# A change to a kernel

A Trainium2 kernel in raw Bass. Each change is traced through the code before it is run; then its result is given, and at the end why.

## The kernel

This version passes the check below. Parts that the changes do not touch are left out, as marked.

~~~python
from contextlib import ExitStack
import numpy as np
import concourse.bass as bass
from concourse import mybir
ALU = mybir.AluOpType
ACT = mybir.ActivationFunctionType
F32 = mybir.dt.float32
BF16 = mybir.dt.bfloat16
I32 = mybir.dt.int32
AX_X = mybir.AxisListType.X
P = 128
HALF = 4
W4 = HALF * P
HP = P // 2
QP = P // 4
# ... lines 16 to 22 stand in the diff
MB = 4
LAGB = 3
# ... lines 25 to 27 left out
def nth(i, part=1, of=1):
    return of * i + part
def build(nc, x, wqkv, wba, wo, ln1, ln2, w1, b1, w2, b2, gate_t, ecb, wd, sh_gu, sh_down,
          c_ident, c_incl, c_after, c_level, c_eye, c_restart, c_slot, out):
    B, T, D = x.shape
    H = wo.shape[1]
    F = w1.shape[1]
    FB = F // P
    E = gate_t.shape[1]
    I = HP
    EG = E // NG
    HALVES = H // HALF
    STEPS = T // P
    TILES = B * STEPS
    GROUPS = TILES * HALVES
    CHUNKS = TILES // CHUNK
# ... lines 44 to 64 left out
    with ExitStack() as ctx:
        def sb(name, shape, dt=F32):
            return ctx.enter_context(nc.sbuf_tensor(name, shape, dt))
        def ps(name):
            return ctx.enter_context(nc.psum_tensor(name, [P, W4], F32))
        def dram(name, shape, dt=F32):
            return nc.dram_tensor(name, shape, dt, kind="Internal").ap()
# ... lines 72 to 84 left out
        ident = sb("ident", [P, P])
        incl = sb("incl", [P, P])
        after = sb("after", [P, P])
        level = sb("level", [P, P])
# ... lines 89 to 96 stand in the diff
        xn = sb("xn", [P, TILES, P])
        stat = sb("stat", [P, TILES, 6])
# ... lines 99 to 102 left out
        beta = sb("beta", [P, TILES, H])
        la = sb("la", [P, TILES, H])
        dec = sb("dec", [P, 3, TILES, H])
# ... lines 106 to 111 stand in the diff
        place = [0]
        def here(n):
            at = place[0]
            place[0] += n
            assert place[0] <= REGION, place[0]
            return region[:, at:at + n]
        n0 = here(2 * CHUNK * P).rearrange("p (a j d) -> p a j d", a=2, j=CHUNK)
        xnT = here(CHUNK * P).rearrange("p (j d) -> p j d", j=CHUNK)
        nTc = here(CHUNK * P).rearrange("p (j d) -> p j d", j=CHUNK)
        place[0] = KEEP
# ... lines 122 to 127 stand in the diff
        sfc = here(NT * E).rearrange("p (t e) -> p t e", t=NT)
        gmx = here(NT * NG).rearrange("p (t e) -> p t e", t=NT)
# ... lines 130 to 157 left out
        row = sb("row", [P, TILES, TOPK], I32)
# ... lines 159 to 183 left out
        qk = sb("qk", [P, 2, 2, W4])
        ssq = sb("ssq", [P, 2 * HALF])
        rn = sb("rn", [P, 3, 2 * HALF])
# ... lines 187 to 201 stand in the diff
        blkP = sb("blkP", [NQ, BASE, BASE])
        base = sb("base", [P, 2, HALVES, HALF, P])
        blocks_dram = dram("blocks_scratch", (NK, H, BASE, BASE))
        inverted_dram = dram("inverted_scratch", (NK, 2 * H, BASE * BASE))
        Wt = sb("Wt", [P, 2, W4])
        Tm = sb("Tm", [P, W4])
        Qm = sb("Qm", [P, W4])
        S = sb("S", [P, B, H, P])
        R = sb("R", [P, W4])
        U = sb("U", [P, W4])
        OT = sb("OT", [P, 2, W4])
# ... lines 213 to 224 left out
        psA = [ps("psA0"), ps("psA1")]
        psB = [ps("psB0"), ps("psB1")]
# ... lines 227 to 229 left out
        psLM = [psM, psL]
        Z0 = CHUNK * E
        def sem(name):
            return ctx.enter_context(nc.semaphore(name))
# ... lines 234 to 236 left out
        constants_ready = sem("constants_ready")
        passed = sem("passed")
        x_in = [sem(f"x_in{k}") for k in range(CHUNKS)]
# ... lines 240 to 286 left out
        kdec_ready = sem("kdec_ready")
# ... lines 288 to 307 stand in the diff
        W_done = sem("W_done")
        T_ready = sem("T_ready")
        W_ready = sem("W_ready")
# ... lines 311 to 365 left out
        def heads(t, n=HALF):
            return t.rearrange("p (h d) -> p h d", h=n)
        def along(t, n):
            return t.unsqueeze(len(t.shape)).to_broadcast([*t.shape, n])
        def across(t, n):
            return t.unsqueeze(1).to_broadcast([t.shape[0], n, t.shape[1]])
        def tile(s):
            return s // 2
# ... lines 374 to 382 left out
        def alive(s, total=GROUPS):
            return 0 <= s < total
# ... lines 385 to 393 left out
        def _(sp):
# ... lines 395 to 401 left out
                sp.dma_start(nT[:, t % 4, :], nT_dram[t]).then_inc(nT_in[t % 4], 16)
# ... lines 403 to 415 stand in the diff
                    sp.dma_start(blocks_dram[k].rearrange("h j i -> j h i"),
                                 MA[c, r:r + 2, :, 0, c].rearrange("j g h i -> j (g h) i")).then_inc(blocks_out, 16)
# ... lines 418 to 420 left out
            def inverses_in_place(t):
                sp.wait_ge(block_steps, nth(t, 2 * BASE, 2 * BASE))
                for a in range(2):
                    sp.dma_start(inverted_dram[:, a * H:(a + 1) * H, :],
# ... lines 425 to 431 stand in the diff
                                 inverted_dram[k].rearrange("n (j i) -> j n i", j=BASE)).then_inc(base_ready, 16)
# ... lines 433 to 490 left out
            for c in range(1, CHUNKS):
# ... lines 492 to 494 left out
            sp.dma_start(b2_sb[:], b2.partition_broadcast(P)).then_inc(weights, 16)
            sp.dma_start(ecb_sb[:], ecb.partition_broadcast(P)).then_inc(weights, 16)
            spill_nT(0)
# ... lines 498 to 504 stand in the diff
                t = tile(s - 2)
# ... lines 506 to 510 left out
                for f in finals_at(s - 2):
# ... lines 512 to 517 stand in the diff
                    if q is not None:
                        load_experts(q)
# ... lines 520 to 523 left out
                if s + 1 < CHUNKS:
                    spill_nT(s + 1)
                if s == min(3, CHUNKS):
                    sp.wait_ge(n0_turned, CHUNKS)
                    sp.wait_ge(logits_done, CHUNKS)
                    sp.wait_ge(nT_out, 16 * CHUNKS)
# ... lines 530 to 535 left out
                    load_rows(nb)
                if qa is not None:
# ... lines 538 to 543 stand in the diff
                    store_s(ft)
                for f in finals_at(s + 1):
# ... lines 546 to 553 left out
        def _(pe):
            def chunk_T(c):
# ... lines 556 to 559 left out
                for j in range(CHUNK):
                    last = nc.tensor.transpose(psB[j // HALF][:, (j % HALF) * P:(j % HALF + 1) * P], xn[:, c * CHUNK + j, :], ident[:])
                last.then_inc(xn_turned, 1)
                for j in range(CHUNK):
                    last = nc.tensor.transpose(psC[j // HALF][:, (j % HALF) * P:(j % HALF + 1) * P], n0[:, c % 2, j, :], ident[:])
                last.then_inc(n0_turned, 1)
# ... lines 566 to 572 stand in the diff
                last.then_inc(logits_done, 1)
                pe.wait_ge(nTc_ready, nth(c, 2, 2))
                for j in range(CHUNK):
                    last = nc.tensor.matmul(bank[:, Z0 + j * NZ:Z0 + (j + 1) * NZ], nTc[:, j, :], wba_sb[:], start=True, stop=True)
                last.then_inc(z_done, 1)
            def cum(c):
                pe.wait_ge(logalpha_ready, nth(c))
                bank = psLM[c % 2]
                n = CHUNK * H
                rhs = la[:, c * CHUNK:(c + 1) * CHUNK, :].rearrange("p t h -> p (t h)")
                nc.tensor.matmul(bank[:, Z0:Z0 + n], ones[:], rhs, start=True, stop=True)
                nc.tensor.matmul(bank[:, Z0 + 2 * n:Z0 + 3 * n], incl[:], rhs, start=True, stop=True)
# ... lines 585 to 591 stand in the diff
                nc.tensor.matmul(psM[:, 0:E], onesb[:], chosen[:, 17 + TILES - 1, :], start=False, stop=True).then_inc(counts_done, 1)
            def ranks(hh):
# ... lines 594 to 599 left out
                nc.tensor.matmul(psM[:, 0:NT * E], earlier[:], chosen[:, 17 + hh * NT:17 + (hh + 1) * NT, :].rearrange("p t e -> p (t e)"),
                                 start=False, stop=True).then_inc(ranks_done, 1)
            def begin():
                pe.wait_ge(early_weights, n_early)
                pe.wait_ge(constants_ready, 2)
# ... lines 605 to 608 left out
            def project(s, what, bank):
                half = s % 2
                return nc.tensor.matmul(psA[bank][:], nT[:, tile(s) % 4, :],
                                        wqkv_sb[:, what, half * W4:(half + 1) * W4], start=True, stop=True)
            def project_qk(s):
                pe.wait_ge(nT_in[tile(s) % 4], nth(tile(s) // 4, 16, 16))
                if alive(s - 1):
                    pe.wait_ge(MA_ready, nth(s - 1, 1, 2))
                project(s, 0, 0).then_inc(q_done, 1)
                if alive(s - 1):
                    pe.wait_ge(MA_ready, nth(s - 1, 2, 2))
# ... lines 620 to 623 left out
            def turn_hat(which, bank):
                for h in range(HALF):
                    last = nc.tensor.transpose(psA[bank][:, h * P:(h + 1) * P], hat[:, which, h * P:(h + 1) * P], ident[:])
                return last
            def turn_kq(s):
                pe.wait_ge(hats_ready, nth(s, 1, 2))
                pe.wait_ge(k_ready, nth(s))
                turn_hat(0, 1).then_inc(k_turned, 1)
# ... lines 632 to 649 stand in the diff
                    nc.tensor.matmul(psA[part][:, j * 2 * P:j * 2 * P + P], kT[:, r, c], kT[:, r, c], start=True, stop=True)
                    last = nc.tensor.matmul(psA[part][:, j * 2 * P + P:(j + 1) * 2 * P], kT[:, r, c], qT[:, c], start=True, stop=True)
                last.then_inc(products_done, 1)
            def first_P(s):
                pe.wait_ge(base_ready, nth(tile(s), 16 * NK, 16 * NK))
                if alive(s - 1):
                    pe.wait_ge(W_ready, nth(s - 1, NW, NW))
                for h in range(HALF):
                    last = nc.tensor.matmul(psB[0][:, h * P:(h + 1) * P], MA[:, s % 4, h, 0, :], base[:, 0, s % 2, h, :], start=True, stop=True)
                last.then_inc(P_done, 1)
            def first_T(s):
# ... lines 661 to 664 left out
                last.then_inc(T_done, 1)
            def second_P(s):
                pe.wait_ge(T_ready, nth(s, 1, 2))
# ... lines 668 to 673 left out
            def second_T(s):
                pe.wait_ge(Q_ready, nth(s, 2, NL))
                pe.wait_ge(W_ready, nth(s, 1, NW))
# ... lines 677 to 681 left out
                last.then_inc(T_done, 1)
            def last_P(s):
                pe.wait_ge(T_ready, nth(s, 2, 2))
                pe.sem_inc(passed, 1)
# ... lines 686 to 689 left out
            def last_W(s):
                pe.wait_ge(Q_ready, nth(s, NL, NL))
                pe.wait_ge(W_ready, nth(s, NW - 1, NW))
                pe.sem_inc(passed, 1)
# ... lines 694 to 708 left out
            def rec_U(s):
                pe.wait_ge(R_ready, nth(s))
                pe.wait_ge(W_ready, nth(s, NW, NW))
# ... lines 712 to 792 left out
            def fin_T(t):
                pe.wait_ge(h0_ready, nth(t))
                nc.tensor.transpose(psL[:, 384:512], h0[:], ident[:]).then_inc(h0_turned, 1)
# ... lines 796 to 808 left out
            for s in range(NSLOTS):
# ... lines 810 to 878 left out
                if qb is not None:
# ... lines 880 to 887 stand in the diff
                    last_W(bs)
# ... lines 889 to 897 left out
        def _(act):
            def use_exp_and_ln():
                act.preload_act_table_set("natural_log_exp_and_others")
# ... lines 901 to 909 left out
            def chunk_nT(c):
# ... lines 911 to 914 left out
                for k in range(2):
                    nc.scalar.activation(nTc[:, k * HALF:(k + 1) * HALF, :], heads(psC[k][:]), ACT.Identity,
                                         bias=ln1_sb[:, 1:2], scale=ln1_sb[:, 0:1]).then_inc(nTc_ready, 1)
# ... lines 918 to 926 left out
            def zero_rows(part, of):
                act.wait_ge(zeros_ready, 1)
                for i in range(part * ZEROS // of, (part + 1) * ZEROS // of):
                    act.dma_start(xs_dram[i * ZR:(i + 1) * ZR, :].rearrange("(p n) d -> p (n d)", p=P), zeros).then_inc(zeroed, 16)
            def gate_exps(c):
# ... lines 932 to 934 left out
                nc.scalar.activation(ez, zm, ACT.Exp, scale=-1.0).then_inc(expz_ready, 1)
                act.wait_ge(clamped, nth(c))
                sc = scores[:, c * CHUNK:(c + 1) * CHUNK, :]
# ... lines 938 to 943 stand in the diff
                bank = psLM[c % 2]
                n = CHUNK * H
                ts = slice(c * CHUNK, (c + 1) * CHUNK)
                nc.scalar.activation(dec[:, 0:2, ts, :], bank[:, Z0 + 2 * n:Z0 + 4 * n].rearrange("p (j t h) -> p j t h", j=2, t=CHUNK),
                                     ACT.Exp, scale=-1.0).then_inc(decays_ready, 1)
                nc.scalar.activation(dec[:, 2, ts, :], bank[:, Z0:Z0 + n].rearrange("p (t h) -> p t h", t=CHUNK), ACT.Exp, scale=-1.0).then_inc(decays_ready, 1)
# ... lines 950 to 955 stand in the diff
                if alive(s - 2):
                    act.wait_ge(hats_ready, nth(s - 2, 2, 2))
                nc.scalar.activation(qk[:, p, 0, :], psA[0][:], ACT.Silu).then_inc(q_ready, 1)
# ... lines 959 to 961 left out
                nc.scalar.activation(qk[:, p, 1, :], psA[1][:], ACT.Silu).then_inc(k_ready, 1)
# ... lines 963 to 968 left out
            def silu_v(s):
# ... lines 970 to 972 left out
                nc.scalar.activation(v[:, s % 4, :], psA[0][:], ACT.Silu).then_inc(v_ready, 1)
            def copy_kT(s):
                act.wait_ge(k_turned, nth(s))
# ... lines 976 to 988 stand in the diff
                               psB[0][0:HP, HALF * HP:W4].rearrange("p (h d) -> p h d", h=HALF)).then_inc(W_ready, 1)
# ... lines 990 to 994 left out
            def rec_OT(s):
# ... lines 996 to 998 left out
                nc.scalar.copy(OT[:, s % 2, :], psC[0][:]).then_inc(OT_ready, 1)
            def moe_xT(q):
                act.wait_ge(xs_turned, nth(q))
                nc.scalar.copy(xsT.rearrange("p j d -> p (j d)"), psM[:]).then_inc(xsT_ready, 1)
            def moe_silu(q):
                act.wait_ge(gu_done, nth(q))
                nc.scalar.activation(sgl, heads(psM[:])[:, :, 0:I], ACT.Silu).then_inc(sgl_ready, 1)
            def moe_y(q):
# ... lines 1007 to 1009 left out
                nc.scalar.copy(ey[:, q % 2].rearrange("p j d -> p (j d)"), psM[:]).then_inc(ey_ready, 1)
            def shared_xT(p):
                act.wait_ge(shx_turned, nth(p))
                nc.scalar.copy(shx[:].rearrange("p j d -> p (j d)"), psM[:, 0:2 * P]).then_inc(shx_ready, 1)
# ... lines 1014 to 1016 left out
            def shared_y(p):
# ... lines 1018 to 1020 left out
                nc.scalar.copy(shy[:].rearrange("p j d -> p (j d)"), psM[:, 0:2 * P]).then_inc(shy_ready, 1)
            def fin_gelu(t):
# ... lines 1023 to 1025 left out
                for k in range(FB):
                    nc.scalar.activation(gel[:, k, :], psL[:, k * P:(k + 1) * P], ACT.Gelu,
                                         bias=b1_sb[:, k:k + 1]).then_inc(gelu_ready, 1)
# ... lines 1029 to 1034 left out
            for s in range(NSLOTS):
# ... lines 1036 to 1067 left out
                    moe_xT(qb)
                if c:
# ... lines 1070 to 1077 stand in the diff
                    decay_exps(s - 1)
                if s + 2 < CHUNKS:
                    chunk_n0(s + 2)
                if s < 2:
                    zero_rows(s, 2)
# ... lines 1083 to 1091 left out
        def _(dve):
            def begin():
                nc.vector.memset(ones[:], 1.0)
# ... lines 1095 to 1103 stand in the diff
                chunk_xn(0)
                nc.vector.memset(zeros, 0.0).then_inc(zeros_ready, 1)
                if CHUNKS > 1:
                    chunk_xn(1)
                chunk_xnT(0)
                chunk_clamp(0)
# ... lines 1110 to 1115 stand in the diff
                dve.wait_ge(x_in[c], 32)
                for j in range(CHUNK):
# ... lines 1118 to 1123 left out
            def chunk_xn(c):
                dve.wait_ge(rstd_ready, nth(c, 2, 6))
                for j in range(CHUNK):
                    t = c * CHUNK + j
                    nc.vector.tensor_scalar(xn[:, t, :], xn[:, t, :], mv[:, t, 0:1], r1[:, t:t + 1],
                                            ALU.subtract, ALU.mult).then_inc(xn_ready, 1)
            def chunk_xnT(c):
# ... lines 1131 to 1133 left out
                for k in range(2):
                    nc.vector.tensor_copy(xnT[:, k * HALF:(k + 1) * HALF, :], heads(psB[k][:])).then_inc(xnT_ready, 1)
            def chunk_clamp(c):
                bank = psLM[c % 2]
# ... lines 1138 to 1142 left out
                nc.vector.tensor_scalar(nz, zp[:, :, H:NZ], -1.0, 0.0, ALU.mult, ALU.max).then_inc(z_ready, 1)
                nc.vector.tensor_scalar(zm[:, :, 0:H], zp[:, :, 0:H], -80.0, None, ALU.max).then_inc(z_ready, 1)
                dve.wait_ge(z_ready, nth(c, 2, 3))
                nc.vector.scalar_tensor_tensor(zm[:, :, H:NZ], nz, 2.0, zp[:, :, H:NZ], ALU.mult, ALU.add).then_inc(z_ready, 1)
                nc.vector.tensor_scalar(scores[:, c * CHUNK:(c + 1) * CHUNK, :].rearrange("p t e -> p (t e)"), bank[:, 0:Z0],
                                        -80.0, None, ALU.max).then_inc(clamped, 1)
            def gates(c):
                dve.wait_ge(expz_ready, nth(c))
                nc.vector.tensor_scalar(ez, ez, 1.0, None, ALU.add).then_inc(sigmoid_ready, 1)
                dve.wait_ge(sigmoid_ready, nth(c, 1, 2))
                nc.vector.reciprocal(beta[:, c * CHUNK:(c + 1) * CHUNK, :], ez[:, :, 0:H]).then_inc(sigmoid_ready, 1)
            def gates_end(c):
# ... lines 1155 to 1160 stand in the diff
                    ins.then_inc(routed, 1)
                    done[0] += 1
                    dve.wait_ge(routed, done[0])
                def choose(val, thr, k, n, m, mask, dst):
# ... lines 1165 to 1170 left out
                    step(nc.vector.tensor_reduce(cnt, g, AX_X, ALU.add))
# ... lines 1172 to 1175 left out
                def groups_scored(hh):
# ... lines 1177 to 1179 left out
                    dve.wait_ge(exps_ready, (hh + 1) * CHUNKS // RH)
# ... lines 1181 to 1205 left out
                def running():
# ... lines 1207 to 1215 left out
                    dve.sem_inc(seen_ready, 1)
                def laid_out():
                    dve.wait_ge(counts_done, 1)
                    step(nc.vector.tensor_scalar(ni[:, 0:E], psM[:, 0:E], float(P - 1), None, ALU.add))
                    dve.sem_inc(counts_taken, 1)
# ... lines 1221 to 1228 left out
                def placed(hh):
# ... lines 1230 to 1233 left out
                    dve.sem_inc(ranks_taken, 1)
# ... lines 1235 to 1238 left out
                    if hh == RH - 1:
                        nc.vector.tensor_scalar(row[:], posk[:, :, 0:TOPK], 1.0, None, ALU.subtract).then_inc(rows_ready, 1)
                return groups_scored, groups_chosen, experts_chosen, running, laid_out, placed
            gt_groups = sb("gt_groups", [P, NT, NG])
            def shares(k):
                nc.vector.tensor_tensor(pick, posm, along(posk[:, :, k], E), ALU.is_equal).then_inc(shares_ready, 1)
                dve.wait_ge(shares_ready, nth(k, 1, 3))
                nc.vector.tensor_tensor(weighed, pick, scores, ALU.mult).then_inc(shares_ready, 1)
                dve.wait_ge(shares_ready, nth(k, 2, 3))
                nc.vector.tensor_reduce(share[:, k, :], weighed, AX_X, ALU.add).then_inc(shares_ready, 1)
            weighed = comb
            def block_rows(t, which):
                def step(ins, done):
                    ins.then_inc(block_steps, 1)
                    dve.wait_ge(block_steps, nth(t, done, 2 * BASE))
# ... lines 1254 to 1268 left out
            def sums(s):
# ... lines 1270 to 1272 left out
                nc.vector.tensor_reduce(ssq[:], qk2.rearrange("p a (h d) -> p (a h) d", h=HALF), AX_X, ALU.add).then_inc(sums_ready, 1)
            def hats(s):
                dve.wait_ge(norms_ready, nth(s, 2, 3))
                p = s % 2
                nc.vector.tensor_tensor(heads(hat[:, 0, :]), heads(qk[:, p, 1, :]), along(rn[:, 0, HALF:2 * HALF], P),
                                        ALU.mult).then_inc(hats_ready, 1)
                nc.vector.tensor_tensor(heads(hat[:, 1, :]), heads(qk[:, p, 0, :]), along(rn[:, 0, 0:HALF], P),
                                        ALU.mult).then_inc(hats_ready, 1)
            def copy_Tq(s):
# ... lines 1282 to 1285 left out
                nc.vector.tensor_copy(qT[:], psA[0][:]).then_inc(qT_ready, 1)
            def products(s):
                r = s % 4
                dve.wait_ge(decay_ready, nth(s))
                if alive(s - 4):
# ... lines 1291 to 1297 stand in the diff
                        d.unsqueeze(2).to_broadcast([P, 2, 2, P]), ALU.mult).then_inc(MA_ready, 1)
            def first_Q(s):
                dve.wait_ge(P_done, nth(s, 1, NL))
                if alive(s - 1):
                    dve.wait_ge(W_done, nth(s - 1))
# ... lines 1303 to 1312 stand in the diff
            def second_TW(s):
                dve.wait_ge(T_done, nth(s, 2, 2))
                nc.vector.tensor_copy(heads(Tm[QP:HP, :])[:, :, 0:QP], psB[1][QP:HP, 0:P].rearrange("p (h d) -> p h d", h=HALF)).then_inc(T_ready, 1)
                for at in (0, HP):
                    lo, hi = slice(at, at + QP), slice(at + QP, at + HP)
                    nc.vector.transpose(heads(Wt[lo, s % 2, :])[:, :, hi], psB[1][hi, 0:P].rearrange("p (h d) -> p h d", h=HALF)).then_inc(W_ready, 1)
            def last_Q(s):
                dve.wait_ge(P_done, nth(s, NL, NL))
                nc.vector.tensor_scalar(Qm[HP:P, 0:W4 // 2], psB[0][HP:P, 0:W4 // 2], -1.0, None,
                                        ALU.mult).then_inc(Q_ready, 1)
# ... lines 1323 to 1342 left out
            def moe_h(q):
                dve.wait_ge(sgl_ready, nth(q))
                nc.vector.tensor_tensor(eh, heads(psM[:])[:, :, I:2 * I], sgl, ALU.mult).then_inc(eh_ready, 1)
# ... lines 1346 to 1348 left out
            def shared_h(p):
                dve.wait_ge(shs_ready, nth(p))
                nc.vector.tensor_tensor(shh[:], psM[:].rearrange("p (j d) -> p j d", j=2)[:, :, P:2 * P], shh[:], ALU.mult).then_inc(shh_ready, 1)
# ... lines 1352 to 1354 left out
            def fin_norm(t):
# ... lines 1356 to 1358 left out
                nc.vector.tensor_tensor(x1[:], psL[:, 256:384], xn[:, t, :], ALU.add).then_inc(x1_ready, 1)
# ... lines 1360 to 1362 left out
                dve.sem_inc(passed, 1)
                nc.vector.bn_aggr(fmv[:], fstat[:]).then_inc(x1stats_ready, 1)
            def fin_h0(t):
                dve.wait_ge(x1rstd_ready, nth(t, 2, 2))
                nc.vector.tensor_scalar(h0[:], x1[:], fmv[:, 0:1], frstd[:, 1:2], ALU.subtract, ALU.mult).then_inc(h0_ready, 1)
            def fin_hT(t):
                dve.wait_ge(h0_turned, nth(t))
                nc.vector.tensor_scalar(hT2[:], psL[:, 384:512], ln2_sb[:, 0:1], ln2_sb[:, 1:2], ALU.mult, ALU.add).then_inc(hT_ready, 1)
            def fin_s(t):
# ... lines 1372 to 1375 left out
                nc.vector.tensor_tensor(fs[:, t % 2, :], psL[:, 256:384], x1b[:], ALU.add).then_inc(s_ready, 1)
            def fin_out(t):
# ... lines 1378 to 1380 left out
                nc.vector.tensor_tensor(fy, sres[:, t % 4, :], gsil[:, t % 2, :], ALU.mult).then_inc(y_ready, 1)
# ... lines 1382 to 1384 left out
                nc.vector.tensor_tensor(fo[:, t % 2, :], fy, xres[:, t % 4, :], ALU.add).then_inc(out_ready, 1)
            def mixing(t):
# ... lines 1387 to 1391 left out
                for k in range(TOPK):
                    nc.vector.scalar_tensor_tensor(m, gath[:, t % 4, k, :], share[:, k, t:t + 1],
                                                   m if k else gath[:, t % 4, TOPK, :], ALU.mult, ALU.add).then_inc(mixed, 1)
# ... lines 1395 to 1398 left out
            for s in range(NSLOTS):
# ... lines 1400 to 1409 left out
                ot = tile(s - LAGF - 1)
# ... lines 1411 to 1416 stand in the diff
                    fin_s(ot)
                if f:
                    fin_norm(ft)
                if 1 <= s < CHUNKS:
# ... lines 1421 to 1473 left out
                if blocks:
                    block_rows(bt, range(12, BASE - 1))
                if s + 2 < CHUNKS:
                    chunk_xn(s + 2)
                if a:
                    products(s)
                if 1 <= s < CHUNKS:
                    gates(s)
                if s == 3:
                    groups_scored(0)
# ... lines 1484 to 1498 left out
        def _(pool):
            def begin():
                pool.wait_ge(constants_ready, 2)
# ... lines 1502 to 1504 left out
            def chunk_rsqrt(c):
# ... lines 1506 to 1510 left out
                nc.gpsimd.tensor_scalar(r0[:], var, EPS, None, ALU.add).then_inc(rstd_ready, 1)
# ... lines 1512 to 1514 left out
                nc.gpsimd.tensor_tensor(r0[:], var, r1[:, ts], ALU.mult).then_inc(rstd_ready, 1)
                pool.wait_ge(rstd_ready, nth(c, 3, 6))
                nc.gpsimd.tensor_tensor(r0[:], r0[:], r1[:, ts], ALU.mult).then_inc(rstd_ready, 1)
                pool.wait_ge(rstd_ready, nth(c, 4, 6))
                nc.gpsimd.tensor_scalar(r0[:], r0[:], EPS, None, ALU.add).then_inc(rstd_ready, 1)
                pool.wait_ge(rstd_ready, nth(c, 5, 6))
                nc.gpsimd.tensor_tensor(r2[:, ts], r0[:], nhalf[:], ALU.pow).then_inc(rstd_ready, 1)
            def scatter(i):
# ... lines 1523 to 1526 left out
                nc.gpsimd.indirect_dma_start(xs_dram, bass.IndirectOffsetOnAxis(row[:, t, k:k + 1], 0), xn[:, t, :], None).then_inc(scattered, 16)
            def gather(t):
# ... lines 1529 to 1534 left out
                for k in range(TOPK):
                    nc.gpsimd.indirect_dma_start(gath[:, t % 4, k, :], None, ys_dram, bass.IndirectOffsetOnAxis(row[:, t, k:k + 1], 0)).then_inc(gathered[t % 4], 16)
            def fin_rsqrt(t):
                pool.wait_ge(x1stats_ready, nth(t, 2, 2))
                pool.sem_inc(passed, 1)
                nc.gpsimd.tensor_scalar(frstd[:, 0:1], fmv[:, 1:2], EPS, None, ALU.add).then_inc(x1rstd_ready, 1)
                pool.wait_ge(x1rstd_ready, nth(t, 1, 2))
                nc.gpsimd.tensor_tensor(frstd[:, 1:2], frstd[:, 0:1], nhalf[:, 0:1], ALU.pow).then_inc(x1rstd_ready, 1)
            def norms(s):
                half = s % 2
                hs = slice(half * HALF, (half + 1) * HALF)
                pool.wait_ge(sums_ready, nth(s))
                if tile(s) % CHUNK == 0:
# ... lines 1548 to 1550 left out
                    if s % 2 == 0:
                        ts = slice(tile(s), tile(s) + CHUNK)
                        nc.gpsimd.tensor_tensor(dec[:, 1, ts, :], dec[:, 1, ts, :], beta[:, ts, :], ALU.mult).then_inc(beta_folded, 1)
# ... lines 1554 to 1556 left out
                pool.sem_inc(passed, 1)
                nc.gpsimd.tensor_scalar(rn[:, 1, :], ssq[:], L2EPS, None, ALU.add).then_inc(norms_ready, 1)
# ... lines 1559 to 1561 left out
                nc.gpsimd.tensor_tensor(rn[:, 2, HALF:2 * HALF], rn[:, 0, HALF:2 * HALF], dec_of(1, s), ALU.mult).then_inc(norms_ready, 1)
                pool.wait_ge(norms_ready, nth(s, 3, 3))
            def scale_qT(s):
                pool.wait_ge(qT_ready, nth(s))
# ... lines 1566 to 1568 left out
                nc.gpsimd.tensor_tensor(qgT[:, s % 4, :], qT[:], Eb[:, s % 2, :], ALU.mult).then_inc(qgT_ready, 1)
            def scale_k(s):
                if alive(s - 4):
# ... lines 1572 to 1596 stand in the diff
                    pool.wait_ge(s_ready, nth(t - 1))
                nc.gpsimd.tensor_tensor(x1b[:], x1[:], b2_sb[:], ALU.add).then_inc(x1b_ready, 1)
            begin()
            for s in range(NSLOTS):
# ... lines 1601 to 1606 left out
                if f:
# ... lines 1608 to 1614 stand in the diff
                    gather(t)
                for i in mine[0:most]:
                    scatter(i)
                if s + 2 < CHUNKS:
                    chunk_rsqrt(s + 2)
# ... lines 1620 to 1627 stand in the diff
                    scatter(i)
def kernel(**inputs):
    import concourse.bacc as bacc
    from concourse.bass_utils import run_bass_kernel_spmd
    a = {k.replace("L0_attn_", "a_").replace("L0_ffn_", "f_"): np.asarray(v) for k, v in inputs.items()}
    D = a["a_x"].shape[-1]
    H = a["a_Wb"].shape[1]
    F = a["a_W1"].shape[1]
    E, two_i, _ = a["f_experts_gate_up"].shape
    I = two_i // 2
# ... lines 1638 to 1644 stand in the diff
    wd[1, :, I:2 * I, P:] = a["f_experts_down"].transpose(0, 2, 1)
    nt = min(RT, tiles)
    restart = np.concatenate([np.arange(nt * E) % E != 0, np.arange(nt * NG) % NG != 0]).astype(np.float32)
    arrays = dict(
        x=a["a_x"],
        wqkv=put(np.stack([a["a_Wq"], a["a_Wk"], a["a_Wv"]], 1)),
        wba=put(np.concatenate([a["a_Wb"], a["a_Wa"]], 1)),
        wo=put(a["a_Wo"].reshape(H, P, D).transpose(1, 0, 2)),
        ln1=put(np.stack([a["a_ln1_w"], a["a_ln1_b"]], 1)),
        ln2=put(np.stack([a["a_ln2_w"], a["a_ln2_b"]], 1)),
# ... lines 1655 to 1678 left out
~~~

## The check

Each version is built for the chip and then run in the instruction-level simulator with its race detector on. The run must end, and the outputs must be finite and agree with the reference within bounds. A version can fail by a data race, a semaphore race, a deadlock, NaN or inf, wrong values, a read of memory that it has not written, or a refusal by the build. The simulator fills memory that was never written with NaN and refuses most reads of bytes that still belong to an earlier tile.

## Change 1, to the kernel above

~~~diff
--- before.py
+++ after.py
@@ -16,7 +16,6 @@
 EPS = 1e-5
 L2EPS = 1e-6
 BASE = 16
-BIG = 30000.0
 NG, KG, TOPK, SCALE = 8, 4, 6, 2.5
 CHUNK = 8
 RT = 16
@@ -89,8 +88,6 @@
         eye = sb("eye", [NQ, BASE, BASE])
         ones = sb("ones", [P, P])
         nhalf = sb("nhalf", [P, 2 * HALF])
-        identb = sb("identb", [P, P], BF16)
-        below = sb("below", [P, P], BF16)
         onesb = sb("onesb", [P, P], BF16)
         earlier = sb("earlier", [P, P], BF16)
         slot_ids = sb("slot_ids", [P, 2])
@@ -106,6 +103,7 @@
         nT = sb("nT", [P, 4, P])
         nT_dram = dram("nT_scratch", (TILES, P, P))
         E_dram = dram("E_scratch", (TILES, H * P))
+        C_dram = dram("C_scratch", (TILES, H * P))
         REGION = 7424
         KEEP = 4736
         region = sb("region", [P, REGION])
@@ -122,6 +120,7 @@
         zm = here(CHUNK * NZ).rearrange("p (t z) -> p t z", t=CHUNK)
         ez = here(CHUNK * NZ).rearrange("p (t z) -> p t z", t=CHUNK)
         nz = here(CHUNK * H).rearrange("p (t z) -> p t z", t=CHUNK)
+        lb = here(CHUNK * H).rearrange("p (t z) -> p t z", t=CHUNK)
         keep = place[0]
         scores = here(TILES * E).rearrange("p (t e) -> p t e", t=TILES)
         place[0] = 0
@@ -187,15 +186,14 @@
         hat = sb("hat", [P, 2, W4])
         Eb = sb("Eb", [P, 2, W4])
         erow = sb("erow", [CHUNK * H, P])
+        crow = sb("crow", [CHUNK * H, P])
         qk2 = hat[:, 0:2, :]
         v = sb("v", [P, 4, W4])
         kdec = sb("kdec", [P, 4, W4])
         kT = sb("kT", [P, 4, W4])
         qT = sb("qT", [P, W4])
         qgT = sb("qgT", [P, 4, W4])
-        rhsD = sb("rhsD", [P, W4])
-        expD = sb("expD", [P, W4])
-        decay = sb("decay", [P, W4])
+        decay = sb("decay", [P, 2, W4])
         MA = sb("MA", [P, 4, HALF, 2, P])
         blkM = sb("blkM", [NQ, BASE, BASE])
         blkT = sb("blkT", [NQ, 2, BASE, BASE])
@@ -288,20 +286,22 @@
         cumT_done = sem("cumT_done")
         erow_ready = sem("erow_ready")
         erow_out = sem("erow_out")
+        bias_ready = sem("bias_ready")
+        logb_ready = sem("logb_ready")
+        crow_out = sem("crow_out")
+        crow_ready = sem("crow_ready")
         E_in = [sem(f"E_in{k}") for k in range(2)]
+        C_in = [sem(f"C_in{k}") for k in range(2)]
         beta_folded = sem("beta_folded")
         k_turned = sem("k_turned")
         q_turned = sem("q_turned")
         kT_ready = sem("kT_ready")
         qT_ready = sem("qT_ready")
         qgT_ready = sem("qgT_ready")
-        rhsD_ready = sem("rhsD_ready")
-        D_done = sem("D_done")
         expD_ready = sem("expD_ready")
         decay_ready = sem("decay_ready")
         products_done = sem("products_done")
         MA_ready = sem("MA_ready")
-        diagonal_set = sem("diagonal_set")
         P_done = sem("P_done")
         Q_ready = sem("Q_ready")
         T_done = sem("T_done")
@@ -403,13 +403,21 @@
             def spill_E(c):
                 sp.wait_ge(erow_ready, nth(c))
                 sp.dma_start(E_dram[c * CHUNK:(c + 1) * CHUNK, :].rearrange("t (h i) -> (t h) i", h=H), erow[:]).then_inc(erow_out, 16)
+            def spill_C(c):
+                sp.wait_ge(crow_ready, nth(c))
+                sp.dma_start(C_dram[c * CHUNK:(c + 1) * CHUNK, :].rearrange("t (h i) -> (t h) i", h=H), crow[:]).then_inc(crow_out, 16)
+            def load_C(s):
+                sp.wait_ge(crow_out, nth(tile(s) // CHUNK, 16, 16))
+                if alive(s - 2):
+                    sp.wait_ge(MA_ready, nth(s - 2, 2, 2))
+                sp.dma_start(decay[:, s % 2, :], C_dram[tile(s), (s % 2) * W4:(s % 2 + 1) * W4].partition_broadcast(P)).then_inc(C_in[s % 2], 16)
             def load_E(s):
                 sp.wait_ge(erow_out, nth(tile(s) // CHUNK, 16, 16))
                 if alive(s - 2):
                     sp.wait_ge(qgT_ready, nth(s - 2))
                 sp.dma_start(Eb[:, s % 2, :], E_dram[tile(s), (s % 2) * W4:(s % 2 + 1) * W4].partition_broadcast(P)).then_inc(E_in[s % 2], 16)
             def blocks_to_partitions(t):
-                sp.wait_ge(diagonal_set, nth(2 * t + 1))
+                sp.wait_ge(MA_ready, nth(2 * t + 1, 2, 2))
                 r = (2 * t) % 4
                 for k in range(NK):
                     c = slice(k * BASE, (k + 1) * BASE)
@@ -425,7 +433,7 @@
                                  blkT[:, a].rearrange("q j i -> q (j i)")).then_inc(inverted_out, 16)
                 sp.wait_ge(inverted_out, nth(t, 32, 32))
                 if alive(t - 1):
-                    sp.wait_ge(T_done, nth(2 * (t - 1) + 1, 1, 2))
+                    sp.wait_ge(T_ready, nth(2 * (t - 1) + 1, 1, 2))
                 for k in range(NK):
                     c = slice(k * BASE, (k + 1) * BASE)
                     sp.dma_start(base[c, :, :, :, c].rearrange("j a g h i -> j (a g h) i"),
@@ -498,7 +506,9 @@
             for t in range(min(4, TILES)):
                 load_nT(t)
             spill_E(0)
+            spill_C(0)
             for k in range(2):
+                load_C(k)
                 load_E(k)
             for s in range(NSLOTS):
                 even = s % 2 == 0
@@ -512,6 +522,8 @@
                     store(f)
                 if blocks:
                     blocks_to_partitions(t)
+                if s >= 1 and alive(s + 1):
+                    load_C(s + 1)
                 if pb is not None:
                     store_batch(pb)
                 for q in (na, nb):
@@ -538,6 +550,7 @@
                     store_batch(qa)
                 if 2 <= s < CHUNKS + 1:
                     spill_E(s - 1)
+                    spill_C(s - 1)
                 if alive(s + 2):
                     load_E(s + 2)
                 if not even and alive(ft, TILES) and s >= LAGF:
@@ -566,7 +579,8 @@
             def chunk_z(c):
                 pe.wait_ge(xnT_ready, nth(c, 2, 2))
                 if c >= 2:
-                    pe.wait_ge(erow_ready, nth(c - 2))
+                    pe.wait_ge(crow_ready, nth(c - 2))
+                    pe.wait_ge(bias_ready, nth(c - 2))
                 bank = psLM[c % 2]
                 for j in range(CHUNK):
                     last = nc.tensor.matmul(bank[:, j * E:(j + 1) * E], xnT[:, j, :], gate_sb[:], start=True, stop=True)
@@ -585,7 +599,8 @@
                 nc.tensor.matmul(bank[:, Z0 + 3 * n:Z0 + 4 * n], after[:], rhs, start=True, stop=True).then_inc(cum_done, 1)
                 nc.tensor.matmul(bank[0:n, 0:P], rhs, incl[:], start=True, stop=True).then_inc(cumT_done, 1)
             def counts():
-                pe.wait_ge(erow_ready, CHUNKS)
+                pe.wait_ge(crow_ready, CHUNKS)
+                pe.wait_ge(bias_ready, CHUNKS)
                 pe.wait_ge(seen_ready, 1)
                 pe.wait_ge(clamped, RH)
                 nc.tensor.matmul(psM[:, 0:E], onesb[:], seenA[:, 16 + TILES - 1, :], start=True, stop=False)
@@ -632,18 +647,10 @@
                 pe.wait_ge(hats_ready, nth(s, 2, 2))
                 pe.wait_ge(v_ready, nth(s))
                 turn_hat(1, 0).then_inc(q_turned, 1)
-            def decays(s):
-                pe.wait_ge(rhsD_ready, nth(s))
-                pe.wait_ge(qT_ready, nth(s))
-                nc.tensor.matmul(psA[0][:], after[:], rhsD[:], start=True, stop=False)
-                for h in range(HALF):
-                    last = nc.tensor.matmul(psA[0][:, h * P:(h + 1) * P], identb[:], below[:], start=False,
-                                            stop=h == HALF - 1)
-                last.then_inc(D_done, 1)
             def products(s, part):
                 if part == 0:
                     pe.wait_ge(kT_ready, nth(s))
-                    pe.wait_ge(expD_ready, nth(s))
+                    pe.wait_ge(qT_ready, nth(s))
                 r = s % 4
                 for j in range(2):
                     c = slice((2 * part + j) * P, (2 * part + j + 1) * P)
@@ -880,8 +887,6 @@
                     moe_hT(qb)
                 if s == SCAT0 - 1:
                     ranks(0)
-                if a:
-                    decays(s)
                 if sp_ is not None:
                     shared_Y(sp_)
                 if b:
@@ -938,6 +943,9 @@
                 nc.scalar.activation(sc, sc, ACT.Exp, scale=-1.0).then_inc(exps_ready, 1)
                 act.wait_ge(sigmoid_ready, nth(c, 1, 2))
                 nc.scalar.activation(la[:, c * CHUNK:(c + 1) * CHUNK, :], ez[:, :, H:NZ], ACT.Ln).then_inc(logz_ready, 1)
+                if c:
+                    act.wait_ge(bias_ready, nth(c - 1))
+                nc.scalar.activation(lb, ez[:, :, 0:H], ACT.Ln).then_inc(logb_ready, 1)
             def decay_exps(c):
                 act.wait_ge(cum_done, nth(c))
                 act.wait_ge(cumT_done, nth(c))
@@ -950,6 +958,9 @@
                 if c:
                     act.wait_ge(erow_out, nth(c - 1, 16, 16))
                 nc.scalar.activation(erow[:], bank[0:n, 0:P], ACT.Exp, scale=-1.0).then_inc(erow_ready, 1)
+                if c:
+                    act.wait_ge(crow_out, nth(c - 1, 16, 16))
+                nc.scalar.copy(crow[:], bank[0:n, 0:P]).then_inc(crow_ready, 1)
             def silu_qk(s):
                 p = s % 2
                 act.wait_ge(q_done, nth(s))
@@ -976,13 +987,16 @@
                 if alive(s - 4):
                     act.wait_ge(KS_done, nth(s - 4))
                 nc.scalar.copy(kT[:, s % 4, :], psA[1][:]).then_inc(kT_ready, 1)
-            def exp_D(s):
-                if s % 2 == 0:
-                    use_exp_and_ln()
-                act.wait_ge(D_done, nth(s))
-                if alive(s - 1):
-                    act.wait_ge(decay_ready, nth(s - 1))
-                nc.scalar.activation(expD[:], psA[0][:], ACT.Exp, scale=-1.0).then_inc(expD_ready, 1)
+            def exp_D(t):
+                use_exp_and_ln()
+                if t % CHUNK == 0:
+                    act.wait_ge(bias_ready, nth(t // CHUNK))
+                for half in range(2):
+                    act.wait_ge(C_in[half], nth(t, 16, 16))
+                    for h in range(HALF):
+                        row = decay[:, half, h * P:(h + 1) * P]
+                        last = nc.scalar.activation(row, row, ACT.Exp, bias=la[:, t, half * HALF + h:half * HALF + h + 1], scale=-1.0)
+                    last.then_inc(expD_ready, 1)
             def last_W(s):
                 act.wait_ge(W_done, nth(s))
                 nc.scalar.copy(heads(Wt[0:HP, s % 2, :])[:, :, HP:P],
@@ -1070,8 +1084,8 @@
                     rec_OT(cs)
                 if qb is not None:
                     moe_silu(qb)
-                if a:
-                    exp_D(s)
+                if a and s % 2 == 0:
+                    exp_D(tile(s))
                 if 1 <= s < CHUNKS:
                     gate_exps(s)
                 if 2 <= s < CHUNKS + 1:
@@ -1095,9 +1109,7 @@
                 nc.vector.memset(nhalf[:], -0.5)
                 nc.vector.memset(onesb[:], 1.0)
                 dve.wait_ge(early_weights, n_early)
-                nc.vector.tensor_copy(identb[:], ident[:])
-                nc.vector.tensor_tensor(earlier[:], incl[:], ident[:], ALU.subtract)
-                nc.vector.tensor_scalar(below[:], incl[:], -BIG, BIG, ALU.mult, ALU.add).then_inc(constants_ready, 2)
+                nc.vector.tensor_tensor(earlier[:], incl[:], ident[:], ALU.subtract).then_inc(constants_ready, 2)
                 chunk_stats(0)
                 if CHUNKS > 1:
                     chunk_stats(1)
@@ -1110,6 +1122,7 @@
                 nc.vector.memset(base[:].rearrange("p a g h i -> p (a g h i)"), 0.0)
                 gates(0)
                 gates_end(0)
+                decay_bias(0)
                 nc.vector.memset(chosen[:, 0:17, :].rearrange("p t e -> p (t e)"), 0.0)
                 nc.vector.memset(seenA[:, 0:16, :].rearrange("p t e -> p (t e)"), 0.0)
             def chunk_stats(c):
@@ -1155,6 +1168,13 @@
                 dve.wait_ge(logz_ready, nth(c))
                 ts = slice(c * CHUNK, (c + 1) * CHUNK)
                 nc.vector.tensor_tensor(la[:, ts, :], la[:, ts, :], nz, ALU.add).then_inc(logalpha_ready, 1)
+            def decay_bias(c):
+                dve.wait_ge(crow_ready, nth(c))
+                dve.wait_ge(logb_ready, nth(c))
+                n = CHUNK * H
+                nc.vector.tensor_tensor(la[:, c * CHUNK:(c + 1) * CHUNK, :],
+                                        psLM[c % 2][:, Z0 + 2 * n:Z0 + 3 * n].rearrange("p (t h) -> p t h", t=CHUNK),
+                                        lb, ALU.subtract).then_inc(bias_ready, 1)
             def router():
                 done = [0]
                 def step(ins):
@@ -1291,7 +1311,7 @@
                     dve.wait_ge(OT_done, nth(s - 4))
                 for part in range(2):
                     dve.wait_ge(products_done, nth(s, part + 1, 2))
-                    d = decay[:, part * 2 * P:(part + 1) * 2 * P].rearrange("p (h i) -> p h i", h=2)
+                    d = decay[:, s % 2, part * 2 * P:(part + 1) * 2 * P].rearrange("p (h i) -> p h i", h=2)
                     nc.vector.tensor_tensor(
                         MA[:, r, 2 * part:2 * part + 2, :, :],
                         psA[part][:].rearrange("p (h a i) -> p h a i", h=2, a=2),
@@ -1303,10 +1323,11 @@
                 nc.vector.tensor_tensor(heads(Qm[:]), heads(psB[0][:]), across(level[:], HALF), ALU.mult).then_inc(Q_ready, 1)
             def first_TW(s):
                 dve.wait_ge(T_done, nth(s, 1, 2))
-                nc.vector.tensor_copy(Tm[:], psB[1][:]).then_inc(T_ready, 1)
+                nc.vector.tensor_tensor(Tm[:], psB[1][:], base[:, 0, s % 2].rearrange("p h d -> p (h d)"), ALU.add).then_inc(T_ready, 1)
                 if alive(s - 2):
                     dve.wait_ge(U_done, nth(s - 2))
-                nc.vector.transpose(Wt[:, s % 2, :], psB[1][:]).then_inc(W_ready, 1)
+                dve.wait_ge(T_ready, nth(s, 1, 2))
+                nc.vector.transpose(Wt[:, s % 2, :], Tm[:]).then_inc(W_ready, 1)
             def second_Q(s):
                 dve.wait_ge(P_done, nth(s, 2, NL))
                 nc.vector.tensor_scalar(Qm[:, 0:P], psB[0][:, 0:P], -1.0, None, ALU.mult).then_inc(Q_ready, 1)
@@ -1411,6 +1432,7 @@
                 o = s % 2 == 1 and alive(s - LAGF - 1)
                 if 2 <= s < CHUNKS + 1:
                     gates_end(s - 1)
+                    decay_bias(s - 1)
                 if c:
                     rec_R(cs)
                 if o:
@@ -1572,25 +1594,11 @@
                     pool.wait_ge(dS_done, nth(s - 4))
                 nc.gpsimd.tensor_tensor(heads(kdec[:, s % 4, :]), heads(qk[:, s % 2, 1, :]),
                                         along(rn[:, 2, HALF:2 * HALF], P), ALU.mult).then_inc(kdec_ready, 1)
-            def rhs_D(s):
-                half = s % 2
-                if alive(s - 1):
-                    pool.wait_ge(D_done, nth(s - 1))
-                nc.gpsimd.tensor_tensor(heads(rhsD[:]), across(incl[:], HALF),
-                                        along(la[:, tile(s), half * HALF:(half + 1) * HALF], P), ALU.mult).then_inc(rhsD_ready, 1)
-            def beta_decay(s):
-                half = s % 2
+            def causal(s):
+                d = heads(decay[:, s % 2, :])
                 pool.wait_ge(expD_ready, nth(s))
-                if alive(s - 1):
-                    pool.wait_ge(MA_ready, nth(s - 1, 2, 2))
-                nc.gpsimd.tensor_tensor(heads(decay[:]), heads(expD[:]),
-                                        along(beta[:, tile(s), half * HALF:(half + 1) * HALF], P), ALU.mult).then_inc(decay_ready, 1)
-            def diagonal(s):
-                m = MA[:, s % 4, :, 0, :]
-                pool.wait_ge(MA_ready, nth(s, 2, 2))
-                pool.sem_inc(passed, 1)
-                nc.gpsimd.affine_select(out=m, in_=m, compare_op=ALU.not_equal, fill=1.0, base=0,
-                                        pattern=[[0, HALF], [-1, P]], channel_multiplier=1).then_inc(diagonal_set, 1)
+                nc.gpsimd.affine_select(out=d, in_=d, compare_op=ALU.is_ge, fill=0.0, base=0,
+                                        pattern=[[0, HALF], [1, P]], channel_multiplier=-1).then_inc(decay_ready, 1)
             def fin_bias(t):
                 pool.wait_ge(x1_ready, nth(t))
                 if t:
@@ -1608,7 +1616,6 @@
                     fin_rsqrt(ft)
                 if a:
                     norms(s)
-                    rhs_D(s)
                 if f:
                     fin_bias(ft)
                 for t in coming[0:1]:
@@ -1620,8 +1627,7 @@
                 if a:
                     scale_qT(s)
                     scale_k(s)
-                    beta_decay(s)
-                    diagonal(s)
+                    causal(s)
                 for t in coming[1:2]:
                     gather(t)
                 for i in mine[most:]:
@@ -1638,7 +1644,7 @@
     tiles = a["a_x"].shape[0] * a["a_x"].shape[1] // P
     put = np.ascontiguousarray
     i, j = np.arange(P)[:, None], np.arange(P)[None, :]
-    level = ((i == j) * 1.0 - ((i // (2 * BASE) == j // (2 * BASE)) & (i // BASE > j // BASE))).astype(np.float32)
+    level = (-1.0 * ((i // (2 * BASE) == j // (2 * BASE)) & (i // BASE > j // BASE))).astype(np.float32)
     wd = np.zeros((2, E, P, 2 * P), np.float32)
     wd[:, :, :, 0:P] = a["f_experts_gate_up"].transpose(0, 2, 1)
     wd[0, :, 0:I, P:] = a["f_experts_down"].transpose(0, 2, 1)
~~~

### Trace

1. Hunks in order.
 - `BIG`, `identb`, `below`, `rhsD`, `expD` go. `C_dram`, `crow` and `lb` (CHUNK*H columns of `region`) arrive. `decay` becomes [P, 2, W4].
 - Semaphores: `bias_ready`, `logb_ready`, `crow_out`, `crow_ready`, `C_in[2]` are new. `rhsD_ready`, `D_done`, `diagonal_set` are removed.
 - SP: `spill_C`, `load_C`; `blocks_to_partitions` waits on MA_ready; the base reload waits on `T_ready`.
 - PE: `chunk_z` and `counts` wait on `crow_ready` and `bias_ready`; `decays` is gone; `products` waits on `qT_ready`.
 - ACT: `gate_exps` writes `lb`; `decay_exps` copies `crow`; `exp_D(t)` works in place on `decay`, on even slots.
 - DVE: constants shortened; `decay_bias` added in `begin` and in the loop; `products` indexes `decay` by s % 2; `first_TW` adds `base`, then transposes `Tm`.
 - Pool: `causal` replaces `rhs_D`, `beta_decay`, `diagonal`. Host: `level` loses its diagonal.

2. Mathematics of the new decay. `ez[:, :, 0:H]` is 1 + exp(-z) after `gates`, so `lb` is -ln(beta). `decay_bias` leaves `la` = cum_j + ln(beta_j). `exp_D` forms exp(-C_i + cum_j + ln beta_j), which is beta_j times the old `expD` for i >= j. `causal` has pattern `[1, P]`, multiplier -1, `is_ge`: it keeps i - j >= 0. The diagonal stays beta rather than 0 or 1; the old order also left MA's second half with it and set only `m` to 1.

3. Does the unset diagonal of MA's first half spoil the inverse? The new `level` has no diagonal and is zero inside each 16-block, so a diagonal entry of P is multiplied by 0 in `first_Q`. The identity term is restored by `+ base` in `first_TW`. Whether `block_rows` or `second_P` reads the diagonal sits in left-out lines. The printed lines compensate for the removal at the first level; the rest stays unknown.

4. Overflow: for i < j the exponent can be positive, up to 127 softplus terms of about 0.69 each, near 88, so exp may reach inf in the upper triangle. Does it get further? `causal` selects 0.0 there before `decay_ready`, and `products` waits for `decay_ready`. No reader sees it, although an inf could exist on the way. It would arise only once slot 0 has begun, and its size depends on unseen inputs.

5. `la` is overwritten by `decay_bias(c)`. Its earlier readers are the `cum` matmuls. `crow_ready` follows `cumT_done`, which rides on the last of those matmuls, and the Trainium skill (TensorE page) says matmuls start and complete in program order. The PSUM read at Z0 + 2n is also after ACT's reads of that bank, because `crow_ready` is ACT's last, on a strict FIFO queue. Bank reuse by `chunk_z(c)` waits on `bias_ready(c-2)`, so that overwrite is ordered.

6. `C_in` and `decay`: `load_C(0)` and `load_C(1)` precede the loop on separate semaphores. Slot s >= 1 issues `load_C(s + 1)` after MA_ready of s - 1. For s = 2: `load_C(3)` waits for MA_ready(1) = 4, and by then C_in[1] has been consumed, so at most one DMA per semaphore is in flight. `exp_D(1)` at slot 2 waits C_in[0] >= 32 and C_in[1] >= 32, both loads being issued by SP in slots 1 and 2. `expD_ready` rises by 2 per tile, matching `nth(s)` in `causal`. `crow` is rewritten only after `crow_out` of c - 1 reaches its full count.

7. `first_TW`: `Tm` adds PSUM and SBUF, one PSUM input, which is legal. The transpose waits for `T_ready` before reading `Tm`. `base` reload now waits `T_ready(2(t-1)+1)`, later than the read by the add, and that covers it.

8. Now `lb` and the order around it. Single buffer, so `gate_exps(c)` has
 `if c: act.wait_ge(bias_ready, nth(c - 1))`, i.e. bias_ready >= c.
 That increment comes from `decay_bias(c - 1)`, which begins
 `dve.wait_ge(crow_ready, nth(c))`, for argument c - 1: crow_ready >= c.
 `crow_ready` reaches c at the end of `decay_exps(c - 1)` on ACT. Where does ACT issue that? The loop prints, in one slot:
 `if 1 <= s < CHUNKS: gate_exps(s)` then `if 2 <= s < CHUNKS + 1: decay_exps(s - 1)`.

9. Run it. Chunk 0: its cumulative work must lie before the loop, since SP runs `spill_E(0)` before the loop and the loop's `decay_exps` starts at chunk 1; ACT's opening lines are left out. So bias_ready = 1 after DVE's `decay_bias(0)`.
 Slot 1: ACT `gate_exps(1)` needs bias_ready >= 1: met. No `decay_exps` here.
 Slot 2: ACT `gate_exps(2)` needs bias_ready >= 2. DVE in slot 2 runs `gates_end(1)`, `decay_bias(1)`, which needs crow_ready >= 2. The second increment is in `decay_exps(1)`, behind `gate_exps(2)` on ACT. ACT waits for DVE, DVE waits for ACT.

10. Is there a second edge in the same place? `gate_exps(2)` also waits sigmoid_ready >= 5 from DVE's `gates(2)`, and `clamped` >= 3. `gates(2)` is printed late in DVE's slot 2, after `decay_bias(1)`. So ACT is blocked even before the `lb` wait. Formerly DVE passed from `gates_end(1)` straight on to those stages, so no cycle existed.

11. Does the loop reach it? This cycle goes through `gate_exps(2)`, hence CHUNKS >= 3; with CHUNKS = 2, slot 2 has only `decay_exps(1)`. CHUNKS = TILES / 8 comes from an unprinted shape. Signs: `min(3, CHUNKS)`, `if s + 2 < CHUNKS` stages on several engines, the split of routing by `hh` with RT = 16 tiles per part, and 16 zero tiles ahead of `seenA`, which suit 32 tiles. All point to CHUNKS >= 4.

12. Space: `decay` at twice the width adds 2 KiB per partition, `crow` 512 bytes; `rhsD` and `expD` free 4 KiB and the two bf16 tiles 512 bytes. Total falls. `lb` takes 64 columns of `region` if H = 8; the assert's remaining slack cannot be formed from printed lines.

13. Weighing: data and PSUM orders close. The possible inf above the diagonal depends on inputs and is masked. The cycle in slot 2 between `gate_exps(2)`, `decay_exps(1)` and `decay_bias(1)` holds on every schedule once there are three chunks. The forecast is a hang, with the chunk count as the one reservation.

Verdict before the run: it deadlocks (chance of passing: 12 in 100).

### Result

The version produced NaN or inf.

~~~text
NonfiniteError: dt.float32@decay_set:[[1024, 128], [1, 128]]_acted has 1216 nonfinite elements, 7.421875%
~~~

## Trying a fix

Step 4 found this: `exp_D` runs before `causal` masks. The view `[[1024, 128], [1, 128]]` is one head of `decay`, whose partition stride is 2 * 512; 1216 of its 16384 values, 7.421875%, overflowed. Bounding comes first. The patch also breaks the slot 2 cycle of steps 9 and 10.

~~~diff
--- before.py
+++ after.py
@@ -288,4 +288,5 @@
         erow_out = sem("erow_out")
         bias_ready = sem("bias_ready")
+        span_ready = sem("span_ready")
         logb_ready = sem("logb_ready")
         crow_out = sem("crow_out")
@@ -944,7 +945,4 @@
                 act.wait_ge(sigmoid_ready, nth(c, 1, 2))
                 nc.scalar.activation(la[:, c * CHUNK:(c + 1) * CHUNK, :], ez[:, :, H:NZ], ACT.Ln).then_inc(logz_ready, 1)
-                if c:
-                    act.wait_ge(bias_ready, nth(c - 1))
-                nc.scalar.activation(lb, ez[:, :, 0:H], ACT.Ln).then_inc(logb_ready, 1)
             def decay_exps(c):
                 act.wait_ge(cum_done, nth(c))
@@ -962,4 +960,8 @@
                     act.wait_ge(crow_out, nth(c - 1, 16, 16))
                 nc.scalar.copy(crow[:], bank[0:n, 0:P]).then_inc(crow_ready, 1)
+                if c:
+                    act.wait_ge(bias_ready, nth(c - 1))
+                act.wait_ge(sigmoid_ready, nth(c, 2, 2))
+                nc.scalar.activation(lb, beta[:, ts, :], ACT.Ln).then_inc(logb_ready, 1)
             def silu_qk(s):
                 p = s % 2
@@ -996,6 +998,8 @@
                     for h in range(HALF):
                         row = decay[:, half, h * P:(h + 1) * P]
-                        last = nc.scalar.activation(row, row, ACT.Exp, bias=la[:, t, half * HALF + h:half * HALF + h + 1], scale=-1.0)
-                    last.then_inc(expD_ready, 1)
+                        last = nc.scalar.activation(row, row, ACT.Relu, bias=la[:, t, half * HALF + h:half * HALF + h + 1], scale=1.0)
+                    last.then_inc(span_ready, 1)
+                    act.wait_ge(span_ready, nth(t, half + 1, 2))
+                    nc.scalar.activation(decay[:, half, :], decay[:, half, :], ACT.Exp, scale=-1.0).then_inc(expD_ready, 1)
             def last_W(s):
                 act.wait_ge(W_done, nth(s))
@@ -1173,7 +1177,7 @@
                 dve.wait_ge(logb_ready, nth(c))
                 n = CHUNK * H
-                nc.vector.tensor_tensor(la[:, c * CHUNK:(c + 1) * CHUNK, :],
-                                        psLM[c % 2][:, Z0 + 2 * n:Z0 + 3 * n].rearrange("p (t h) -> p t h", t=CHUNK),
-                                        lb, ALU.subtract).then_inc(bias_ready, 1)
+                nc.vector.scalar_tensor_tensor(la[:, c * CHUNK:(c + 1) * CHUNK, :],
+                                               psLM[c % 2][:, Z0 + 2 * n:Z0 + 3 * n].rearrange("p (t h) -> p t h", t=CHUNK),
+                                               -1.0, lb, ALU.mult, ALU.subtract).then_inc(bias_ready, 1)
             def router():
                 done = [0]
@@ -1433,5 +1437,4 @@
                 if 2 <= s < CHUNKS + 1:
                     gates_end(s - 1)
-                    decay_bias(s - 1)
                 if c:
                     rec_R(cs)
@@ -1502,4 +1505,6 @@
                 if 1 <= s < CHUNKS:
                     gates(s)
+                if 2 <= s < CHUNKS + 1:
+                    decay_bias(s - 1)
                 if s == 3:
                     groups_scored(0)
~~~

`Relu` forms max(0, C_i - cum_j - ln beta_j), so `Exp` with scale -1 never exceeds 1, and entries with i >= j keep their value. `lb` now comes from the lasting `beta` in `decay_exps`, and `decay_bias` follows `gates`, so ACT and DVE no longer wait in a circle. The risks are readers of MA's diagonal or of `psL` in left-out lines, and the activation table in force. One semaphore is added, no space. Chance of passing: 66 in 100.

The patched version passed the check.

The pass shows that bounding the exponent removes the nonfinite values: a cure, not run on a chip. It does not show that the slot 2 cycle was real, since no run tested that reordering alone and the chunk count is unprinted. `causal` keeps its place after the exponential. By the code the masked elements end as 0 with or without the bound, so that part of the patch changes only what is written before `causal`, which the check inspects. Given up are the single ScalarE pass over `decay`, now `Relu` per head and then `Exp` per half, and the early `decay_bias`, which now stands behind `gates`.

## Why change 1 failed

The deciding rule is the check's: an output that an activation writes is tested for NaN or inf, whoever reads it later. It is read from the message, which names the activation's own output although `causal` overwrites the masked elements afterwards.

Before the change, `below` held `BIG` = 30000 outside the causal part, and the matmuls of `decays` added it ahead of the exponential, so those elements came out as 0. What it was added to was a sum of nonnegative `la` terms, taken through `after` and `incl`, which by their names and use are masks of 0 and 1. So the old exponent was not positive even without `BIG`. The change replaces that sum with the difference of two running sums, which can make the exponent positive for i < j.

By the code, the select in `causal` replaces them before `decay_ready`, so no product would read an inf: the checker objects first.

The trace in hindsight. Step 4 reached the place and closed it wrongly: it let `causal` and "No reader sees it" settle the matter. Its 0.69 per term was a guess; 127 of them give 87.6, just under fp32 overflow near 88.7, and larger terms pass it. Step 1 listed `BIG`, `below` and `rhsD` as gone, and no step compared the old exponent, which could not be positive, with the new difference.

The cycle of steps 8 to 10 stands on the printed lines for three or more chunks, but no run showed it. It would bite in slot 2, while `exp_D(0)` already runs in slot 0, so an overflow there ends the run first, and step 13 was wrong to forecast a hang as the outcome. The patched version does not have it: `lb` is made from `beta` in `decay_exps`, so `gate_exps` no longer waits for `bias_ready`, and `decay_bias` follows `gates`. Both halves are needed, because step 10 found a second edge that the `lb` wait alone does not explain.

To carry over. When a mask is moved from before an exponential to after it, or the exponent becomes a difference of running sums, bound the exponent over the elements to be masked: a check on intermediate values sees the overflow even if every reader comes after the mask.
